# A change to a kernel

A Trainium2 kernel in raw Bass. Each change is traced through the code before it is run; then its result is given, and at the end why.

## The kernel

This version passes the check below. Parts that the changes do not touch are left out, as marked.

~~~python
import math
from collections import namedtuple
from contextlib import ExitStack, contextmanager
import concourse.bass as bass
from concourse import mybir
ACT = mybir.ActivationFunctionType
ALU = mybir.AluOpType
AXX = mybir.AxisListType.X
F32 = mybir.dt.float32
U8 = mybir.dt.uint8
B_ALL = 32
P = 128
NB = 8
GB = 4
NG = NB // GB
GT = GB * P
L = 77
# ... lines 18 to 21 left out
def sublayer(nc, names):
    with ExitStack() as ctx:
        sems = {}
        nums = []
        for n in names.split():
            h = ctx.enter_context(nc.semaphore(f"{n}_{nc.next_id()}"))
            sems[n] = h
            nums.append(h.num)
        yield namedtuple("Semaphores", sems)(**sems), ctx
        nums.sort()
        first = prev = nums[0]
        for v in nums[1:] + [None]:
            if v is None or v != prev + 1:
                nc.gpsimd.sem_clear(range(first, prev + 1))
                first = v
            prev = v
        nc.all_engine_barrier()
def bc(ap, shape):
    return ap.broadcast_to(shape)
def pe_transpose4(nc, tiles, bank, ident):
    for j, t in enumerate(tiles):
        ins = nc.tensor.transpose(bank[:, j * P:(j + 1) * P], t, ident)
    return ins
def dve_ln_stats(nc, dve, E, s, k, src):
    st, mv = E.ln_stats[k % 2], E.ln_mv[k % 2]
    for b in range(GB):
        ins = nc.vector.bn_stats(st[:, b, :], src[:, b, :])
    ins.then_inc(s.ln_stats, 1)
    dve.wait_ge(s.ln_stats, k + 1)
    for b in range(GB):
        ins = nc.vector.bn_aggr(mv[:, b, :], st[:, b, :])
    ins.then_inc(s.ln_var, 1)
def dve_ln_apply(nc, dve, E, s, k, src, dst, scale=None, shift=None):
    mv, rstd = E.ln_mv[k % 2], E.ln_rstd[k % 2]
    dve.wait_ge(s.ln_std, k + 1)
    nc.vector.reciprocal(rstd[:], E.ln_std[k % 2][:]).then_inc(s.ln_rstd, 1)
    dve.wait_ge(s.ln_rstd, k + 1)
    for b in range(GB):
        ins = nc.vector.tensor_scalar(dst[:, b, :], src[:, b, :], mv[:, b, 0:1], rstd[:, b:b + 1],
                                      ALU.subtract, ALU.mult)
    if scale is not None:
        ins.then_inc(s.ln_core, 1)
        dve.wait_ge(s.ln_core, 2 * k + 1)
        ins = nc.vector.tensor_tensor(dst, dst, bc(scale.unsqueeze(1), [P, GB, P]), ALU.mult)
        ins.then_inc(s.ln_core, 1)
        dve.wait_ge(s.ln_core, 2 * k + 2)
        ins = nc.vector.tensor_tensor(dst, dst, bc(shift.unsqueeze(1), [P, GB, P]), ALU.add)
    return ins
def dve_layernorm(nc, dve, E, s, k, src, dst, scale=None, shift=None):
    dve_ln_stats(nc, dve, E, s, k, src)
    return dve_ln_apply(nc, dve, E, s, k, src, dst, scale, shift)
def act_table(nc, E, func):
    nc.scalar.activation(E.act_warm[:], E.eps5[:], func)
def act_layernorm(nc, act, E, s, k):
# ... lines 76 to 81 stand in the diff
def alloc_common(nc, ctx, E):
    def t(n, s, d=F32):
        return ctx.enter_context(nc.sbuf_tensor(n, s, d))
    E.x = t("x_res", [P, NB, P]); E.r = t("r_res", [P, NB, P]); E.xt = t("x_T", [P, NB * P]); E.ctxT = t("ctx_T", [DC, NB, L])
    E.vmask8 = t("vmask8", [P, NB, L], U8); E.tmask8 = t("tmask8", [P, NB], U8)
    E.act_warm = t("act_warm", [P, 1])
    E.ln_stats = [t(f"ln_stats{i}", [P, GB, 6]) for i in range(2)]
    E.ln_mv = [t(f"ln_mv{i}", [P, GB, 2]) for i in range(2)]
    E.ln_std = [t(f"ln_std{i}", [P, GB]) for i in range(2)]
    E.ln_rstd = [t(f"ln_rstd{i}", [P, GB]) for i in range(2)]
    E.ps = ctx.enter_context(nc.psum_tensor("banks", [P, 8, 512], F32))
# ... lines 93 to 102 stand in the diff
    PB = 2
# ... lines 104 to 371 stand in the diff
    NJ = H * D // P
    CG = GB * L
    proj = [("k", g, j) for g in range(NG) for j in range(NJ)] + [("q", g, j) for g in range(NG) for j in range(NJ)] + \
           [("v", t, 0) for t in range(NB)]
    NU = len(proj)
    with sublayer(nc, "xt_ps xt u_ps ua ud vz pz rb s_ps mx sub ex sm rz nm pt_ps pt zt_ps zt o_ps res w_ld" + LN) as (s, ctx):
        sb = E.scratch(ctx)
        QT = sb("QT", [P, NJ, NB * P]); KT = sb("KT", [P, NJ, NB, 2, L]); VA = sb("VA", [P, NB, H * D])
        MX = sb("MX", [P, 2, H]); SM = sb("SM", [P, 3, H, L]); SU = sb("SU", [P, 2, H]); RZ = sb("RZ", [P, 2, H])
        PT = sb("PT", [P, 2, H, P]); ZT = sb("ZT", [P, 2, NJ * P])
        XB = E.r
        on_act = [u for u in range(NU) if u % 2 == 0]
        on_dve = [u for u in range(NU) if u % 2 == 1]
        def unit_out(u):
# ... lines 386 to 392 left out
        def done(eng, u):
            if u % 2 == 0:
                eng.wait_ge(s.ua, u // 2 + 1)
            else:
                eng.wait_ge(s.ud, u // 2 + 1)
        with nc.Block() as block:
            @block.sync
            def _(sp):
                for dst, src in prefetch:
                    sp.dma_start(dst, src).then_inc(s.w_ld, 16)
# ... lines 403 to 405 left out
            def _(pe):
                for g in range(NG):
                    pe_transpose4(nc, [E.x[:, g * GB + b, :] for b in range(GB)], PS[:, 4 + g, :], E.ident).then_inc(s.xt_ps, 1)
                for u, (kind, a, j) in enumerate(proj):
                    if u >= 4:
                        done(pe, u - 4)
                    if kind == "k":
                        nc.tensor.matmul(PS[:, u % 4, 0:CG], W.wk[:, j * P:(j + 1) * P],
                                         E.ctxT[:, a * GB:(a + 1) * GB, :].rearrange("c b l -> c (b l)"), start=True, stop=True).then_inc(s.u_ps, 1)
                    elif kind == "v":
                        nc.tensor.matmul(PS[0:L, u % 4, :], E.ctxT[:, a, :], W.wv, start=True, stop=True).then_inc(s.u_ps, 1)
                    else:
                        pe.wait_ge(s.xt, a + 1)
                        nc.tensor.matmul(PS[:, u % 4, :], W.wq[:, j * P:(j + 1) * P], E.xt[:, a * GT:(a + 1) * GT],
                                         start=True, stop=True).then_inc(s.u_ps, 1)
                for u in range(NU - 4, NU):
                    done(pe, u)
                def scores(t):
                    if t >= 2:
                        pe.wait_ge(s.sub, t - 1)
# ... lines 426 to 428 left out
                    ins.then_inc(s.s_ps, 1)
                def transposes(t):
                    pe.wait_ge(s.nm, t + 1)
                    for a in range(2):
                        k = 2 * t + a
                        if k >= 2:
                            pe.wait_ge(s.pt, k - 1)
                        for h in range(4):
                            ins = nc.tensor.transpose(PS[0:L, 4 + a, h * P:(h + 1) * P], SM[:, t % 3, 4 * a + h, :], E.ident)
                        ins.then_inc(s.pt_ps, 1)
                def mix(t):
                    if t >= 1:
                        pe.wait_ge(s.zt, t)
                    for a in range(2):
                        pe.wait_ge(s.pt, 2 * t + a + 1)
                        for h in range(4 * a, 4 * a + 4):
                            ins = nc.tensor.matmul(PS[h % 2 * D:(h % 2 + 1) * D, 6, h // 2 * P:(h // 2 + 1) * P], VA[:, t, h * D:(h + 1) * D],
                                                   PT[:, t % 2, h, :], start=True, stop=True)
                    ins.then_inc(s.zt_ps, 1)
                def project(t):
                    pe.wait_ge(s.zt, t + 1)
                    if t >= 1:
                        pe.wait_ge(s.res, t)
                    for j in range(NJ):
                        ins = nc.tensor.matmul(PS[:, 7, 0:P], ZT[:, t % 2, j * P:(j + 1) * P], W.wo[:, j, :], start=j == 0, stop=j == NJ - 1)
                    ins.then_inc(s.o_ps, 1)
# ... lines 455 to 464 left out
            def _(act):
                act_table(nc, E, ACT.Exp)
                for g in range(NG):
                    act.wait_ge(s.xt_ps, g + 1)
                    nc.scalar.copy(E.xt[:, g * GT:(g + 1) * GT], PS[:, 4 + g, :]).then_inc(s.xt, 1)
                for u in on_act:
                    act.wait_ge(s.u_ps, u + 1)
                    if proj[u][0] == "v":
                        act.wait_ge(s.vz, 1)
# ... lines 474 to 505 left out
            def _(dve):
# ... lines 507 to 515 left out
                for i in range(NB + 3):
                    if i < NB:
                        sc = PS[:, 2 * (i % 2):2 * (i % 2) + 2, 0:4 * L].rearrange("p a (h l) -> p a h l", l=L)
# ... lines 519 to 547 left out
def moe(nc, E, kind, coming=(), store=None):
    W, PS = E.w, E.ps
# ... lines 550 to 565 left out
    with sublayer(nc, "rm_stats rm_var rm_m2 rm_ms rm_std rm_rstd tn xt_ps xt cn cn_ps cn_row lg_ps lg m8 m8m rep sel sub ex "
                      "selx den rden wt wt_ps wtT_ps wtT b2_ps acc0 accb b1 "
                      "xo c_ld st h_ps act_done dve_h glu sig gs gl2 lin hid y_ps acc res" + LN) as (s, ctx):
        sb = E.scratch(ctx)
        TN = sb("TN", [P, NB, P]) if rms else None
# ... lines 571 to 576 left out
        T1 = sb("T1", [P, 2, GT]); T2 = sb("T2", [P, 2, GT]); T3 = sb("T3", [P, 2, GT])
        R = sb("R", [P, NB, P])
        CN = sb("CN", [P, NE]); CNR = sb("CNR", [P, NE]); HALF = sb("HALF", [P, P]) if kind == "gated" else None
        b1p = sb("b1p", [P, NE, 2]) if kind == "swiglu" else None
        src = TN if rms else E.x
        with nc.Block() as block:
# ... lines 583 to 681 left out
            def _(act):
# ... lines 683 to 689 left out
                for u, (e, g) in enumerate(units):
# ... lines 691 to 698 left out
                    if kind == "gelu":
                        for j in range(4):
                            act.wait_ge(s.h_ps, first[u] + j + 1)
                            ins = nc.scalar.activation(HT[:, u % 2, j, :], PS[:, (first[u] + j) % 4, :], ACT.Gelu,
                                                       bias=W.b1[:, e, j:j + 1]).then_inc(s.act_done, 1)
# ... lines 704 to 740 left out
            def _(dve):
                if rms:
                    for g in range(NG):
                        st, mv = E.ln_stats[g], E.ln_mv[g]
# ... lines 745 to 901 left out
def l1_attn(nc, E):
    W, PS = E.w, E.ps
    H, D = 16, 8
    with sublayer(nc, "xt_ps xt qk_ps v_ps neg pos ex q v kv_ps kvm ks kvd n_ps den rz zn zt_ps zt o_ps rb res" + LN) as (s, ctx):
        sb = E.scratch(ctx)
        NEGP = sb("NEG", [P, 2 * NG, GT]); Q = sb("Q", [P, 2 * NG, GT])
        V = sb("V", [P, NB, P + 1])
        KVD = sb("KVD", [P, 2, P + H]); KS = sb("KS", [P, NB]); DEN = sb("DEN", [P, 2, H]); RZ = sb("RZ", [P, 2, H])
        ZN = sb("ZN", [P, 2, P]); ZT = sb("ZT", [P, 2, P]); R = E.r
# ... lines 911 to 940 left out
                def project(t):
                    pe.wait_ge(s.zn, t + 1)
                    if t >= 2:
                        pe.wait_ge(s.res, t - 1)
                    else:
                        pe.wait_ge(s.q, 2 * NG)
                    nc.tensor.transpose(PS[:, 4 + t % 2, 0:P], ZN[:, t % 2, :], E.ident).then_inc(s.zt_ps, 1)
                    pe.wait_ge(s.zt, t + 1)
                    o = PS[:, 4 + t % 2, P:2 * P]
                    nc.tensor.matmul(o, ZT[:, t % 2, :], W.wo, start=True, stop=True).then_inc(s.o_ps, 1)
# ... lines 951 to 999 left out
                def normalise(t):
                    dve.wait_ge(s.n_ps, t + 1)
                    n = PS[:, 2 + t % 2, :]
                    nc.vector.tensor_scalar(DEN[:, t % 2, :], n[:, P:P + H], 1e-6, None, ALU.add).then_inc(s.den, 1)
                    dve.wait_ge(s.den, t + 1)
                    nc.vector.reciprocal(RZ[:, t % 2, :], DEN[:, t % 2, :]).then_inc(s.rz, 1)
                    dve.wait_ge(s.rz, t + 1)
                    if t >= 2:
                        dve.wait_ge(s.zt_ps, t - 1)
                    nc.vector.tensor_tensor(ZN[:, t % 2, :].rearrange("p (h d) -> p h d", d=D), n[:, 0:P].rearrange("p (h d) -> p h d", d=D),
                                            bc(RZ[:, t % 2, :].unsqueeze(2), [P, H, D]), ALU.mult).then_inc(s.zn, 1)
# ... lines 1011 to 1028 left out
def xattn16(nc, E):
    W, PS = E.w, E.ps
    H, D = 16, 8
    CG = GB * L
    S = P + D
    with sublayer(nc, "xt_ps xt q_ps q k_ps k v_ps v vz vb pz kd rb s_ps mx sub ex sm rz nm pt_ps pt zt_ps zt o_ps res" + LN) as (s, ctx):
        sb = E.scratch(ctx)
        QT = sb("QT", [P, NG, GT]); KT = sb("KT", [P, NB, L]); VA = sb("VA", [L, NB, P]); VB = sb("VB", [P, 2, H * S])
        KD = sb("KD", [P, 2, H, L]); MX = sb("MX", [P, 2, H]); SM = sb("SM", [P, 3, H, L])
        PT = sb("PT", [P, 2, H, P]); SU = sb("SU", [P, 2, H]); RZ = sb("RZ", [P, 2, H]); ZT = sb("ZT", [P, 2, P])
# ... lines 1039 to 1096 left out
                def project(t):
                    pe.wait_ge(s.zt, t + 1)
                    nc.tensor.matmul(PS[:, 6 + t % 2, P:2 * P], ZT[:, t % 2, :], W.wo, start=True, stop=True).then_inc(s.o_ps, 1)
# ... lines 1100 to 1207 left out
def gla(nc, E):
    W, PS = E.w, E.ps
    H, D, C = 16, 64, 64
    HD = H * D
    NJ = HD // P
# ... lines 1213 to 1220 left out
    with sublayer(nc, "xt_ps xt xn zero pair gb u eg lg la lm sq qc kc ssq ssm lss rn qn kn v0 v1 exs kqd rt dece dec qt kt qdt at s1 oe ot res" + LN) as (s, ctx):
        sb = E.scratch(ctx)
        XN = sb("XN", [P, NB, P])
# ... lines 1224 to 1421 left out
                        nc.vector.tensor_copy((QN if n == "Q" else KN)[:, p], pr).then_inc(s.qc if n == "Q" else s.kc, 1)
# ... lines 1423 to 1461 left out
def ffn(nc, E, post_norm=False):
    W, PS = E.w, E.ps
    NH = 4
    with sublayer(nc, "xn xt_ps xt h_ps hid y_ps xr res po pr" + LN) as (s, ctx):
        sb = E.scratch(ctx)
        XN = sb("XN", [P, NB, P]); HT = sb("HT", [P, NG, NH, GT]); R = sb("R", [P, NB, P])
# ... lines 1468 to 1527 left out
def l2_xattn_in(nc, E, prefetch=(), stores=None, coming=()):
    W, PS = E.w, E.ps
    H, D, TOP = 4, 32, 32
    CG = GB * L
    NRD = TOP // 8
    with sublayer(nc, "xt_ps xt q_ps q k_ps k v_ps v xn tm mb s_ps sc m8 wk sub ex ne nx exn den rden wh aw att at_ps at c_ps ct f_ps f x1 x2 mk bf w_ld st_x c_ld st" + LN) as (s, ctx):
        sb = E.scratch(ctx)
        U = sb("U", [P, NB, P]); FO = sb("FO", [P, NB, 2 * P])
        vmask = sb("vmask", [P, NB, L]); tmask = sb("tmask", [P, NB])
        QT = sb("QT", [P, NG, GT]); KT = sb("KT", [P, NB, L]); V = sb("V", [L, NB, P]); XN = sb("XN", [P, NB, P])
        MB = sb("MB", [P, NB, L]); TM = sb("TM", [P, NB])
        SC = sb("SC", [P, NG, H, GB, L]); WK = sb("WK", [P, H, GB, L]); M8 = sb("M8", [P, NG, NRD, H, GB, 8])
# ... lines 1540 to 1542 left out
        with nc.Block() as block:
# ... lines 1544 to 1630 left out
            def _(dve):
# ... lines 1632 to 1664 left out
                for g in range(NG):
# ... lines 1666 to 1668 left out
                    for r in range(NRD):
                        src = SC[:, g] if r == 0 else WK[:]
# ... lines 1671 to 1697 left out
def s4d_kernel(nc, E, k_dram, prefetch=()):
    W = E.w
    N = 64
# ... lines 1701 to 1703 left out
        sb = E.scratch(ctx)
# ... lines 1705 to 1707 left out
        NR_ = sb("NR", [P, N]); NI = sb("NI", [P, N]); T = [sb(f"T{i}", [P, N]) for i in range(8)]
# ... lines 1709 to 1822 left out
def s4d_conv(nc, E, k_dram, u_dram, y_dram, prefetch):
    PS = E.ps
    DCH = 16
    NCH = P // DCH
    with sublayer(nc, "u_ld t_ld0 t_ld1 ur_ps ur y_ps y y_st w_ld") as (s, ctx):
        sb = E.scratch(ctx)
        U = sb("U", [P, B_ALL, P]); Y = sb("Y", [P, B_ALL, P]); T = sb("T", [P, 2, DCH, P]); UR = sb("UR", [P, B_ALL, P])
        t_ld = [s.t_ld0, s.t_ld1]
        with nc.Block() as block:
            @block.sync
            def _(sp):
                sp.dma_start(U[:], u_dram).then_inc(s.u_ld, 16)
                for c in range(NCH):
                    if c >= 2:
                        sp.wait_ge(s.y_ps, c - 1)
                    src = k_dram[c * DCH:(c + 1) * DCH, :]
# ... lines 1839 to 1880 left out
    ffn(nc, E, post_norm=True)
def l3_attn(nc, E):
    W = E.w
    PS = E.ps
    with sublayer(nc, "xt_ps xt qk_ps qk v_ps v s_ps mx sub ex pt_ps pt z_ps rz zn res" + LN) as (s, ctx):
        sb = E.scratch(ctx)
        QT = sb("QT", [P, 2, GT]); KT = sb("KT", [P, 2, GT]); VA = sb("VA", [P, 2, GB, P + 1])
        nmax = sb("nmax", [P, 2, GB]); SM = sb("SM", [P, 2, GB, P]); PT = sb("PT", [P, 2, GB, P])
        rz = sb("rz", [P, 2, GB]); R = sb("R", [P, NB, P])
        with nc.Block() as block:
# ... lines 1891 to 1938 left out
            def _(dve):
# ... lines 1940 to 1944 left out
                for g in range(NG):
                    sc = PS[:, g, :].rearrange("p (b k) -> p b k", b=GB)
# ... lines 1947 to 1978 left out
        E.weights[layer] = namedtuple("Weights", w)(**w)
    return todo
def load_block(nc, todo):
    with sublayer(nc, "ld_sp ld_act") as (s, ctx):
        with nc.Block() as block:
# ... lines 1984 to 1991 left out
            def _(act):
                part = todo[1::2]
                for dst, src in part:
                    act.dma_start(dst, src).then_inc(s.ld_act, 16)
# ... lines 1996 to 1999 left out
        E = Environment()
        E.weights = {}
# ... lines 2002 to 2017 left out
        E.ident, E.ones_row, E.eps5, E.eps6, E.one = c["ident"], c["ones_row"], c["eps5"], c["eps6"], c["one"]
        E.ln2_20, E.headmask, E.flip = c["ln2_20"], c["headmask"], c["flip"]
# ... lines 2020 to 2077 left out
                run("l3_attn", l3_attn)
                run("l3_xattn", l3_xattn)
                run("l3_ffn", l3_ffn, coming=inputs(bass.ds((i * NB + NB) % B_ALL, NB)),
                    store=[out[:, bass.ds(i * NB + g * GB, GB)] for g in range(NG)])
def layout(i):
    import numpy as np
    col = lambda v: v.reshape(-1, 1)
    row = lambda v: v.reshape(1, -1)
    rep = lambda v: np.broadcast_to(v.reshape(1, -1), (P, v.size))
    split = lambda w: w.reshape(w.shape[0] // P, P, w.shape[1]).transpose(1, 0, 2)
    esplit = lambda w: w.reshape(w.shape[0], w.shape[1] // P, P, w.shape[2]).transpose(2, 0, 1, 3)
    d = {}
    def put(layer, **arrays):
        for k, a in arrays.items():
            d[f"{layer}__{k}"] = a
# ... lines 2093 to 2113 stand in the diff
    put("l0_ffn", scale=rep(g("norm_scale")), gw=g("gate_w"), gb=rep(g("gate_b")),
        w1=g("mlp1_w").reshape(8, P, 256, 2).transpose(1, 0, 3, 2), b1=g("mlp1_b").reshape(8, 2, P, 2).transpose(2, 0, 3, 1),
        w2=esplit(g("mlp2_w")), b2=g("mlp2_b"))
    g = lambda n: i["L1_attn_" + n]
    put("l1_attn", wq=g("Wq").T, wk=g("Wk").T, wv=g("Wv").T, wo=g("Wo").T, bq=col(g("bq")), bk=row(g("bk")), bv=rep(g("bv")), bo=rep(g("bo")))
    g = lambda n: i["L1_xattn_" + n]
    put("l1_xattn", wq=g("w_q"), wk=g("w_k"), wv=g("w_v"), wo=g("w_o"), bq=col(g("b_q")), bk=col(g("b_k")), bv=rep(g("b_v")), bo=rep(g("b_o")))
    g = lambda n: i["L1_ffn_" + n]
    put("l1_ffn", gw=np.concatenate([g("router_w"), g("shared_gate_w")], 1), w1=g("w1").transpose(1, 0, 2), w2=g("w2").transpose(1, 0, 2),
        sgu=g("shared_gate_up"), sd=g("shared_down"))
    g = lambda n: i["L2_attn_" + n]
    put("l2_attn", wq=g("Wq"), wk=g("Wk"), wv=g("Wv"), wg=g("Wg"), bg=rep(g("bg")), wo=split(g("Wo")), ln1w=rep(g("ln1_w")), ln1b=rep(g("ln1_b")),
        ln2w=rep(g("ln2_w")), ln2b=rep(g("ln2_b")), fw1=g("W1"), fb1=g("b1").reshape(4, P).T, fw2=split(g("W2")), fb2=rep(g("b2")))
    g = lambda n: i["L2_xattn_" + n]
# ... lines 2128 to 2183 left out
~~~

## The check

Each version is built for the chip and then run in the instruction-level simulator with its race detector on. The run must end, and the outputs must be finite and agree with the reference within bounds. A version can fail by a data race, a semaphore race, a deadlock, NaN or inf, wrong values, a read of memory that it has not written, or a refusal by the build. The simulator fills memory that was never written with NaN and refuses most reads of bytes that still belong to an earlier tile.

## Change 1, to the kernel above

~~~diff
--- before.py
+++ after.py
@@ -76,6 +76,18 @@
     act.wait_ge(s.ln_var, k + 1)
     nc.scalar.activation(E.ln_std[k % 2][:], E.ln_mv[k % 2][:, :, 1], ACT.Sqrt,
                          bias=E.eps5[:]).then_inc(s.ln_std, 1)
+def act_rstd(nc, act, E, s, k):
+    act.wait_ge(s.ln_var, k + 1)
+    nc.scalar.activation(E.ln_std[k % 2][:], E.ln_mv[k % 2][:, :, 1], ACT.Ln, bias=E.eps5[:]).then_inc(s.ln_std, 1)
+    act.wait_ge(s.ln_std, k + 1)
+    nc.scalar.activation(E.ln_rstd[k % 2][:], E.ln_std[k % 2][:], ACT.Exp, scale=-0.5).then_inc(s.ln_rstd, 1)
+def dve_ln_scale(nc, dve, E, s, k, src, dst):
+    mv, rstd = E.ln_mv[k % 2], E.ln_rstd[k % 2]
+    dve.wait_ge(s.ln_rstd, k + 1)
+    for b in range(GB):
+        ins = nc.vector.tensor_scalar(dst[:, b, :], src[:, b, :], mv[:, b, 0:1], rstd[:, b:b + 1], ALU.subtract, ALU.mult)
+    return ins
+EXP_LN = "natural_log_exp_and_others"
 LN = " ln_stats ln_var ln_std ln_rstd ln_core"
 def grp(x, g):
     return x[:, g * GB:(g + 1) * GB, :]
@@ -93,10 +105,12 @@
     def scratch(c):
         return lambda n, s: c.enter_context(nc.sbuf_tensor(f"{n}_{nc.next_id()}", s, F32))
     E.scratch = scratch
+BF16 = mybir.dt.bfloat16
 def l0_attn(nc, E):
     W, PS = E.w, E.ps
     H, D, DV, VK = 32, 32, 8, 16
     K = P + VK
+    S = DV + 1
     NJ = H * D // P
     NR = H // 8
     N = NB * NR
@@ -104,268 +118,292 @@
     NP = NB // PB
     PTOK = PB * P
     NPR = PB * NR
-    NU = 2 * NJ
-    NPROD = NU + 1
-    S = P + DV
+    HALVES = NB * 2
     SCALE = float(D) ** -0.5
-    with sublayer(nc, "xt_ps xt u_ps rotB rot v vz kz kb_even kb_odd vp s_ps ms mx nx ex rz nm pt_ps pt zt_ps zt o_ps res" + LN) as (s, ctx):
+    TAKE = [["X"], ["K0", "Q0"], ["K1"], ["Q1", "V"], ["K2"], ["Q2"], ["K3"], ["Q3"]]
+    FIRST = ["X", "K0", "Q0", "V", "K1", "Q1", "K2", "Q2", "K3", "Q3"]
+    def due(n):
+        return [(item, n // NPR + 1) for item in TAKE[n % NPR]] if n // NPR + 1 < NP else []
+    with sublayer(nc, "cst vkc one xt_ps xt kq_ps raw flip0 flip1 cosm sinm rot v_ps v s_ps mx sub ex pt_ps pt z_ps rz zn zt_ps zt o_ps res" + LN) as (s, ctx):
         sb = E.scratch(ctx)
-        QT = sb("QT", [P, 2, NJ, PTOK]); KT = sb("KT", [P, 2, NJ, PB, P]); KB = sb("KB", [P, 2, NJ // 2, 4, P])
-        RA = sb("RA", [P, 2, PTOK]); RB = sb("RB", [P, 2, PTOK])
-        VA = sb("VA", [P, 2, PB, H * DV]); VP = sb("VP", [P, 2, 16 * S])
-        SM = sb("SM", [P, 3, 8, K]); SV = sb("SV", [P, 2, 8, VK]); MX = sb("MX", [P, 2, 8]); NX = sb("NX", [P, 2, 8])
-        SU = sb("SU", [P, 2, 8]); RZ = sb("RZ", [P, 2, 8])
-        PT = sb("PT", [P, 2, 9, P]); ZT = sb("ZT", [P, 2, P])
+        XT = sb("XT", [P, 2, PTOK])
+        QT = sb("QT", [P, 2, NJ, PTOK]); KT = sb("KT", [P, 2, NJ, PB, K])
+        RAW = sb("RAW", [P, 2, 2, 2, PTOK]); FL = sb("FL", [P, 2, 2, 2, PTOK])
+        VA = sb("VA", [P, 2, PB, H, S])
+        SM = sb("SM", [P, 3, 9, P]); MX = sb("MX", [P, 2, 4, 2])
+        PT = sb("PT", [P, 2, 9, P])
+        RZ = sb("RZ", [P, 2, 2, 8]); ZN = sb("ZN", [P, 2, 2, 8, DV]); ZT = sb("ZT", [P, 2, P])
+        MASK = ctx.enter_context(nc.sbuf_tensor(f"maskb_{nc.next_id()}", [P, 2, K], BF16))
+        IDB = ctx.enter_context(nc.sbuf_tensor(f"identb_{nc.next_id()}", [P, P], BF16))
         R = E.r
-        kb = lambda m: s.kb_odd if m % 2 else s.kb_even
-        def pieces(n):
-            p, i = n // NPR + 1, n % NPR
-            return [(p, u) for u in range(NPROD * i // NPR, NPROD * (i + 1) // NPR)] if p < NP else []
-        FIRST = [(0, u) for u in range(NPROD)]
-        def piece_read(eng, p, u):
-            if u == 0:
-                eng.wait_ge(s.v, p + 1)
+        flips = (s.flip0, s.flip1)
+        order = [(item, 0) for item in FIRST]
+        for n in range(N + 2):
+            if n >= 2:
+                order += [("T0", n - 2), ("T1", n - 2), ("T2", n - 2)]
+            order += due(n)
+        place = {item: k for k, item in enumerate(order)}
+        def ring(item, n):
+            return PS[:, 4 + place[item, n] % 2, :]
+        def ring_free(pe, item, n):
+            k = place[item, n] - 2
+            if k < 0:
+                return
+            before, m = order[k]
+            if before[0] == "T":
+                pe.wait_ge(s.pt, 3 * m + int(before[1]) + 1)
+            elif before == "X":
+                pe.wait_ge(s.xt, m + 1)
+            elif before == "V":
+                pe.wait_ge(s.v, m + 1)
             else:
-                eng.wait_ge(s.rotB, NU * p + u)
+                pe.wait_ge(s.raw, 8 * m + 2 * int(before[1]) + (before[0] == "Q") + 1)
+        def z_of(m):
+            return PS[:, 6 + m % 2, 0:2 * 8 * S].rearrange("p (r h e) -> p r h e", r=2, e=S)
+        def zt_of(m):
+            return PS[:, 6 + m % 2, 256:256 + P]
+        def o_of(t):
+            return PS[:, 7, 384:384 + P]
         with nc.Block() as block:
             @block.tensor
             def _(pe):
-                for g in range(NG):
-                    pe_transpose4(nc, [E.x[:, g * GB + b, :] for b in range(GB)], PS[:, 6 + g, :], E.ident).then_inc(s.xt_ps, 1)
-                def produce(p, u):
-                    k = NPROD * p + u
-                    bank = PS[:, 2 + k % 2, :]
-                    if k >= 2:
-                        piece_read(pe, (k - 2) // NPROD, (k - 2) % NPROD)
-                    pe.wait_ge(s.xt, p * PB // GB + 1)
-                    xt = E.xt[:, p * PTOK:(p + 1) * PTOK]
-                    if u == 0:
+                def produce(item, p):
+                    bank = ring(item, p)
+                    ring_free(pe, item, p)
+                    if item == "X":
                         for b in range(PB):
-                            ins = nc.tensor.matmul(bank[:, b * 256:(b + 1) * 256], xt[:, b * P:(b + 1) * P], W.wv, start=True, stop=True)
+                            ins = nc.tensor.transpose(bank[:, b * P:(b + 1) * P], E.x[:, p * PB + b, :], E.ident)
+                        ins.then_inc(s.xt_ps, 1)
+                    elif item == "V":
+                        for b in range(PB):
+                            ins = nc.tensor.matmul(bank[:, b * 256:(b + 1) * 256], XT[:, p % 2, b * P:(b + 1) * P], W.wv, start=True, stop=True)
+                        ins.then_inc(s.v_ps, 1)
                     else:
-                        j = (u - 1) % NJ
-                        for c, w in enumerate((W.wk, W.wkf) if u <= NJ else (W.wq, W.wqf)):
-                            ins = nc.tensor.matmul(bank[:, c * PTOK:(c + 1) * PTOK], w[:, j * P:(j + 1) * P], xt, start=True, stop=True)
-                    ins.then_inc(s.u_ps, 1)
+                        if item == "K0":
+                            pe.wait_ge(s.xt, p + 1)
+                        w = W.wk if item[0] == "K" else W.wq
+                        for jj in range(2):
+                            j = 2 * int(item[1]) + jj
+                            ins = nc.tensor.matmul(bank[:, jj * PTOK:(jj + 1) * PTOK], w[:, j * P:(j + 1) * P], XT[:, p % 2, :], start=True, stop=True)
+                        ins.then_inc(s.kq_ps, 1)
                 def scores(n):
                     p, t, r = n // NPR, n // NR, n % NR
                     b = t % PB
-                    pe.wait_ge(s.rot, NU * p + NJ + (2 * r + 2 if b == 0 else NJ))
-                    if n % 2 == 0:
-                        pe.wait_ge(kb(n // 2), 64 * (n // 4 + 1))
+                    if b == 0:
+                        pe.wait_ge(s.rot, 2 * (NR * p + r + 1))
                     if n >= 1:
-                        pe.wait_ge(s.ms, n)
+                        pe.wait_ge(s.sub, n)
+                    for i in range(4):
+                        nc.tensor.matmul(PS[:, i, 0:2 * K], IDB[:], MASK[:].rearrange("p a k -> p (a k)"), start=True, stop=False)
                     for jj in range(2):
                         j = 2 * r + jj
-                        nc.tensor.matmul(PS[:, jj, :], QT[:, p % 2, j, b * P:(b + 1) * P],
-                                         KB[:, n // 2 % 2, j % 4].rearrange("p i k -> p (i k)"), start=True, stop=True)
-                    if n == 0:
-                        pe.wait_ge(s.xt, NG)
-                    if n % NR == NR - 1 and t:
-                        pe.wait_ge(s.res, t)
-                    for jj in range(2):
-                        j = 2 * r + jj
-                        ins = nc.tensor.matmul(PS[:, 7, jj * 64:(jj + 1) * 64], QT[:, p % 2, j, b * P:(b + 1) * P], W.vk[:, j, :], start=True, stop=True)
+                        for i in range(4):
+                            ins = nc.tensor.matmul(PS[:, i, jj * K:(jj + 1) * K], QT[32 * i:32 * (i + 1), p % 2, j, b * P:(b + 1) * P],
+                                                   KT[32 * i:32 * (i + 1), p % 2, j, b, :], start=False, stop=jj == 1)
                     ins.then_inc(s.s_ps, 1)
-                def mix(n, between):
-                    r, p = n % NR, n % 2
-                    z = PS[:, 6, 0:P]
-                    half = lambda c: [nc.tensor.matmul(z, VP[:, n // 2 % 2, (8 * p + h) * P:(8 * p + h + 1) * P], PT[:, p, h, :],
-                                                       start=p == 0 and h == 0, stop=False) for h in range(4 * c, 4 * c + 4)]
-                    pe.wait_ge(s.nm, n + 1)
-                    for c in range(3):
-                        if c == 2:
-                            for p_, u in between:
-                                produce(p_, u)
-                        k = 3 * n + c
-                        if k >= 2:
-                            pe.wait_ge(s.pt, k - 1)
-                        if c < 2:
-                            for i in range(4):
-                                ins = nc.tensor.transpose(PS[:, 4 + k % 2, i * P:(i + 1) * P], SM[:, n % 3, 4 * c + i, 0:P], E.ident)
+                def weights_T(n, c):
+                    item = f"T{c}"
+                    if c == 0:
+                        pe.wait_ge(s.ex, n + 1)
+                    ring_free(pe, item, n)
+                    for q in range(3):
+                        ins = nc.tensor.transpose(ring(item, n)[:, q * P:(q + 1) * P], SM[:, n % 3, 3 * c + q, :], E.ident)
+                    ins.then_inc(s.pt_ps, 1)
+                def mix(n, c):
+                    r, t, m = n % NR, n // NR, n // 2
+                    p, b = t // PB, t % PB
+                    z = z_of(m)
+                    pe.wait_ge(s.pt, 3 * n + c + 1)
+                    if c == 0:
+                        if n % NPR == 0:
+                            pe.wait_ge(s.v, p + 1)
+                        if n % 2 == 0 and m >= 2:
+                            pe.wait_ge(s.zt, m - 1)
+                            if m % 2:
+                                pe.wait_ge(s.res, m // 2)
+                    for q in range(3):
+                        h = 3 * c + q - 1
+                        if h < 0:
+                            ins = nc.tensor.matmul(z[:, r % 2].rearrange("p h e -> p (h e)"), PT[:, n % 2, 0, :], W.vv[:, r, :], start=True, stop=False)
                         else:
-                            if p == 0:
-                                pe.wait_ge(s.vp, n // 2 + 1)
-                                if n >= 2:
-                                    pe.wait_ge(s.zt, n // 2)
-                            half(0)
-                            ins = nc.tensor.transpose(PS[:, 4 + k % 2, 0:P], SV[:, p].rearrange("p h k -> p (h k)"), E.ident)
-                        ins.then_inc(s.pt_ps, 1)
-                    pe.wait_ge(s.pt, 3 * n + 2)
-                    half(1)
-                    pe.wait_ge(s.pt, 3 * n + 3)
-                    nc.tensor.matmul(z, W.vv[:, r, :], PT[:, p, 8, :], start=False, stop=p == 1).then_inc(s.zt_ps, 1)
+                            ins = nc.tensor.matmul(z[:, r % 2, h, :], PT[:, n % 2, h + 1, :], VA[:, p % 2, b, 8 * r + h, :], start=False, stop=h == 7)
+                    if c == 2:
+                        ins.then_inc(s.z_ps, 1)
+                def out_T(m):
+                    pe.wait_ge(s.zn, m + 1)
+                    nc.tensor.transpose(zt_of(m), ZN[:, m % 2].rearrange("p r h e -> p (r h e)"), E.ident).then_inc(s.zt_ps, 1)
                 def project(t):
                     pe.wait_ge(s.zt, 2 * t + 2)
-                    if t < NB - 1:
-                        pe.wait_ge(s.ms, NR * (t + 1) + 3)
                     for c in range(2):
-                        ins = nc.tensor.matmul(PS[:, 7, 256:256 + P], ZT[:, c, :], W.wo[:, c, :], start=c == 0, stop=c == 1)
+                        ins = nc.tensor.matmul(o_of(t), ZT[:, c, :], W.wo[:, c, :], start=c == 0, stop=c == 1)
                     ins.then_inc(s.o_ps, 1)
-                for p, u in FIRST:
-                    produce(p, u)
-                for n in range(N + 3):
+                pe.wait_ge(s.cst, 1)
+                pe.wait_ge(s.vkc, 2)
+                for item in FIRST:
+                    produce(item, 0)
+                for n in range(N + 4):
                     if n < N:
                         scores(n)
-                    if n < 2:
-                        for p, u in pieces(n):
-                            produce(p, u)
-                    elif n < N + 2:
-                        mix(n - 2, pieces(n) if n < N else [])
-                    if n >= 3 and (n - 3) % NR == NR - 1:
-                        project((n - 3) // NR)
+                    live = 2 <= n < N + 2
+                    if live:
+                        weights_T(n - 2, 0)
+                        weights_T(n - 2, 1)
+                    if n >= 4 and n % 2 == 0:
+                        out_T((n - 4) // 2)
+                    if live:
+                        mix(n - 2, 0)
+                        weights_T(n - 2, 2)
+                        mix(n - 2, 1)
+                    for item, p in due(n):
+                        produce(item, p)
+                    if live:
+                        mix(n - 2, 2)
+                    if n >= 7 and (n - 7) % NR == 0:
+                        project((n - 7) // NR)
             @block.sync
             def _(sp):
-                sp.wait_ge(s.kz, 1)
-                for m in range(2 * NB):
-                    t, c = m // 2, m % 2
-                    sp.wait_ge(s.rot, t // PB * NU + (NJ // 2 if c == 0 and t % PB == 0 else NJ))
-                    if m >= 2:
-                        sp.wait_ge(s.s_ps, 2 * m - 2)
+                for q in range(NP * NR):
+                    sp.wait_ge(s.raw, 2 * q + 2)
+                    if q >= 2:
+                        sp.wait_ge(s.rot, 2 * (q - 1))
                     for i in range(4):
-                        sp.dma_start(KB[D * i:D * (i + 1), m % 2, :, i, :],
-                                     KT[D * i:D * (i + 1), t // PB % 2, 4 * c:4 * c + 4, t % PB, :]).then_inc(kb(m), 16)
-                sp.wait_ge(s.kb_even, 64 * NB)
-                sp.wait_ge(s.kb_odd, 64 * NB)
+                        for o in range(2):
+                            a, b = D * i + 16 * o, D * i + 16 * (1 - o)
+                            sp.dma_start(FL[a:a + 16, q % 2], RAW[b:b + 16, q % 2]).then_inc(flips[q % 2], 16)
+                for f in flips:
+                    sp.wait_ge(f, 128 * (NP * NR // 2))
             @block.scalar
             def _(act):
-                act_table(nc, E, ACT.Exp)
-                for g in range(NG):
-                    act.wait_ge(s.xt_ps, g + 1)
-                    nc.scalar.copy(E.xt[:, g * GT:(g + 1) * GT], PS[:, 6 + g, :]).then_inc(s.xt, 1)
-                def values(m):
-                    t = m // 2
-                    act.wait_ge(s.v, t // PB + 1)
-                    nc.scalar.copy(VP[:, m % 2].rearrange("k (h s) -> k h s", s=S)[:, :, 0:DV],
-                                   VA[:, t // PB % 2, t % PB, (m % 2) * P:(m % 2 + 1) * P].rearrange("k (h d) -> k h d", d=DV)).then_inc(s.vp, 1)
-                def output(m):
-                    act.wait_ge(s.zt_ps, 2 * m + 2)
+                nc.scalar.preload_act_table_set(EXP_LN)
+                def take(item, p):
+                    if item == "V":
+                        return
+                    bank = ring(item, p)
+                    if item == "X":
+                        act.wait_ge(s.xt_ps, p + 1)
+                        if p >= 2:
+                            act.wait_ge(s.kq_ps, 8 * (p - 1))
+                            act.wait_ge(s.v_ps, p - 1)
+                        nc.scalar.copy(XT[:, p % 2, :], bank[:, 0:PTOK]).then_inc(s.xt, 1)
+                        return
+                    r, a = int(item[1]), int(item[0] == "Q")
+                    q = NR * p + r
+                    act.wait_ge(s.kq_ps, 2 * q + a + 1)
+                    if q >= 2:
+                        act.wait_ge(flips[q % 2], 128 * (q // 2))
+                        act.wait_ge(s.cosm, 2 * (q - 1))
+                    bias = W.bq if a else W.bk
+                    for jj in range(2):
+                        ins = nc.scalar.activation(RAW[:, q % 2, a, jj, :], bank[:, jj * PTOK:(jj + 1) * PTOK], ACT.Identity,
+                                                   bias=bias[:, 2 * r + jj:2 * r + jj + 1])
+                    ins.then_inc(s.raw, 1)
+                def out_copy(m):
+                    act.wait_ge(s.zt_ps, m + 1)
                     if m >= 2:
                         act.wait_ge(s.o_ps, m // 2)
-                    nc.scalar.copy(ZT[:, m % 2, :], PS[:, 6, 0:P]).then_inc(s.zt, 1)
-                act.wait_ge(s.vz, 1)
-                values(0)
-                values(1)
-                for e in range(N + 3):
-                    n = e - 2
-                    if 0 <= n < N:
-                        if n >= 2:
-                            act.wait_ge(s.zt_ps, n - 1)
+                    nc.scalar.copy(ZT[:, m % 2, :], zt_of(m)).then_inc(s.zt, 1)
+                for item in FIRST:
+                    take(item, 0)
+                for n in range(N + 8):
+                    live = 2 <= n < N + 2
+                    if live:
                         for c in range(3):
-                            k = 3 * n + c
+                            k = 3 * (n - 2) + c
                             act.wait_ge(s.pt_ps, k + 1)
-                            if c < 2:
-                                nc.scalar.copy(PT[:, n % 2, 4 * c:4 * c + 4, :].rearrange("p h q -> p (h q)"), PS[:, 4 + k % 2, :]).then_inc(s.pt, 1)
-                            else:
-                                nc.scalar.copy(PT[:, n % 2, 8, :], PS[:, 4 + k % 2, 0:P]).then_inc(s.pt, 1)
-                            if c == 0 and n and n % 2 == 0:
-                                output(n // 2 - 1)
-                    elif n == N:
-                        output(n // 2 - 1)
-                    if e < N:
-                        act.wait_ge(s.nx, e + 1)
-                        if e >= 2:
-                            act.wait_ge(s.rz, e - 1)
-                        for h in range(8):
-                            ins = nc.scalar.activation(SM[:, e % 3, h, :], SM[:, e % 3, h, :], ACT.Exp, scale=SCALE,
-                                                       bias=NX[:, e % 2, h:h + 1], accum_out=SU[:, e % 2, h:h + 1])
-                        ins.then_inc(s.ex, 1)
-                    if e == N - 1:
-                        act_layernorm(nc, act, E, s, 0)
-                    if n and n % 2 == 0 and 0 < n < N and n // 2 + 1 < 2 * NB:
-                        values(n // 2 + 1)
-                act_layernorm(nc, act, E, s, 1)
+                            if c == 0 and n >= 4:
+                                act.wait_ge(s.z_ps, n - 3)
+                            nc.scalar.copy(PT[:, n % 2, 3 * c:3 * c + 3, :].rearrange("p h q -> p (h q)"), ring(f"T{c}", n - 2)[:, 0:3 * P]).then_inc(s.pt, 1)
+                            if c == 1 and n >= 4 and n % 2 == 0:
+                                out_copy((n - 4) // 2)
+                    elif n >= 4 and n % 2 == 0 and (n - 4) // 2 < HALVES:
+                        out_copy((n - 4) // 2)
+                    for item, p in due(n):
+                        take(item, p)
+                    if n < N:
+                        act.wait_ge(s.sub, n + 1)
+                        nc.scalar.activation(SM[:, n % 3], SM[:, n % 3], ACT.Exp, scale=SCALE).then_inc(s.ex, 1)
+                    if n >= GB * NR + 6 and (n - GB * NR - 6) % (GB * NR) == 0:
+                        act_rstd(nc, act, E, s, (n - GB * NR - 6) // (GB * NR))
             @block.gpsimd
             def _(pool):
-                nc.gpsimd.memset(KB[:], 0.0).then_inc(s.kz, 1)
-                nc.gpsimd.memset(VP[:], 0.0).then_inc(s.vz, 1)
-                def rotate(p, u):
-                    if u == 0:
-                        return
-                    q = NU * p + u - 1
-                    if p >= 2 and u == 1:
+                for p in range(2):
+                    nc.gpsimd.tensor_copy(KT[:, p, :, :, P:K], bc(W.vk.unsqueeze(2), [P, NJ, PB, VK])).then_inc(s.vkc, 1)
+                nc.gpsimd.memset(VA[:, :, :, :, DV:S], 1.0).then_inc(s.one, 1)
+                for q in range(NP * NR):
+                    p, r = q // NR, q % NR
+                    pool.wait_ge(s.raw, 2 * q + 2)
+                    if p >= 2:
                         pool.wait_ge(s.s_ps, NPR * (p - 1))
-                    pool.wait_ge(s.rotB, q + 1)
-                    out = KT[:, p % 2, u - 1].rearrange("p b k -> p (b k)") if u <= NJ else QT[:, p % 2, u - 1 - NJ, :]
-                    nc.gpsimd.tensor_tensor(out, RA[:, q % 2, :], RB[:, q % 2, :], ALU.add).then_inc(s.rot, 1)
-                for p, u in FIRST:
-                    rotate(p, u)
-                for e in range(N + 1):
-                    n = e - 1
-                    if n >= 0:
-                        pool.wait_ge(s.rz, n + 1)
-                        nc.gpsimd.tensor_tensor(SM[:, n % 3, :, 0:P], SM[:, n % 3, :, 0:P], bc(RZ[:, n % 2, :].unsqueeze(2), [P, 8, P]), ALU.mult)
-                        if n >= 2:
-                            pool.wait_ge(s.pt_ps, 3 * (n - 1))
-                        nc.gpsimd.tensor_tensor(SV[:, n % 2], SM[:, n % 3, :, P:K], bc(RZ[:, n % 2, :].unsqueeze(2), [P, 8, VK]),
-                                                ALU.mult).then_inc(s.nm, 1)
-                    if e < N:
-                        for p, u in pieces(e):
-                            rotate(p, u)
+                    outs = (KT[:, p % 2, 2 * r:2 * r + 2].rearrange("p j b k -> p (j b) k")[:, :, 0:P],
+                            QT[:, p % 2, 2 * r:2 * r + 2].rearrange("p j (b q) -> p (j b) q", b=PB))
+                    for a in range(2):
+                        nc.gpsimd.tensor_tensor(outs[a], RAW[:, q % 2, a].rearrange("p j (b q) -> p (j b) q", b=PB),
+                                                bc(E.cos.unsqueeze(1), [P, 4, P]), ALU.mult).then_inc(s.cosm, 1)
+                    pool.wait_ge(s.cosm, 2 * q + 2)
+                    pool.wait_ge(s.sinm, q + 1)
+                    for a in range(2):
+                        nc.gpsimd.tensor_tensor(outs[a], outs[a], FL[:, q % 2, a].rearrange("p j (b q) -> p (j b) q", b=PB), ALU.add).then_inc(s.rot, 1)
             @block.vector
             def _(dve):
-                def read(p, u):
-                    k = NPROD * p + u
-                    bank = PS[:, 2 + k % 2, :]
-                    dve.wait_ge(s.u_ps, k + 1)
-                    if u == 0:
-                        if p >= 2:
-                            dve.wait_ge(s.vp, 2 * PB * (p - 1))
-                        nc.vector.tensor_tensor(VA[:, p % 2], bank.rearrange("p (b n) -> p b n", b=PB),
-                                                bc(W.bv.unsqueeze(1), [P, PB, H * DV]), ALU.add).then_inc(s.v, 1)
-                        return
-                    q, j = NU * p + u - 1, (u - 1) % NJ
-                    if q >= 2:
-                        dve.wait_ge(s.rot, q - 1)
-                    biases = (W.bk, W.bkf) if u <= NJ else (W.bq, W.bqf)
-                    for c, (buf, bb, table) in enumerate(zip((RA, RB), biases, (E.cos, E.sin))):
-                        ins = nc.vector.scalar_tensor_tensor(buf[:, q % 2, :].rearrange("p (b q) -> p b q", b=PB),
-                                                             bank[:, c * PTOK:(c + 1) * PTOK].rearrange("p (b q) -> p b q", b=PB), bb[:, j:j + 1],
-                                                             bc(table.unsqueeze(1), [P, PB, P]), ALU.add, ALU.mult)
-                    ins.then_inc(s.rotB, 1)
-                def reciprocal(n):
-                    dve.wait_ge(s.ex, n + 1)
-                    if n >= 2:
-                        dve.wait_ge(s.nm, n - 1)
-                    nc.vector.reciprocal(RZ[:, n % 2, :], SU[:, n % 2, :]).then_inc(s.rz, 1)
+                nc.vector.tensor_copy(MASK[:], bc(E.causal.unsqueeze(1), [P, 2, K]))
+                nc.vector.tensor_copy(IDB[:], E.ident).then_inc(s.cst, 1)
+                def values(p):
+                    dve.wait_ge(s.v_ps, p + 1)
+                    if p == 0:
+                        dve.wait_ge(s.one, 1)
+                    if p >= 2:
+                        dve.wait_ge(s.z_ps, NPR * (p - 1))
+                    nc.vector.tensor_tensor(VA[:, p % 2, :, :, 0:DV], ring("V", p).rearrange("p (b h d) -> p b h d", b=PB, d=DV),
+                                            bc(W.bv.rearrange("p (h d) -> p h d", d=DV).unsqueeze(1), [P, PB, H, DV]), ALU.add).then_inc(s.v, 1)
+                def turn(q):
+                    dve.wait_ge(flips[q % 2], 128 * (q // 2 + 1))
+                    f = FL[:, q % 2].rearrange("p a j (b q) -> p (a j b) q", b=PB)
+                    nc.vector.tensor_tensor(f, f, bc(E.sin.unsqueeze(1), [P, 8, P]), ALU.mult).then_inc(s.sinm, 1)
                 def softmax_in(n):
+                    sc = PS[:, 0:4, 0:2 * K].rearrange("p i (a k) -> p i a k", k=K)
+                    dve.wait_ge(s.s_ps, n + 1)
+                    nc.vector.tensor_reduce(MX[:, n % 2], sc, AXX, ALU.max).then_inc(s.mx, 1)
+                    dve.wait_ge(s.mx, n + 1)
                     if n >= 3:
                         dve.wait_ge(s.pt_ps, 3 * (n - 2))
-                        dve.wait_ge(s.nm, n - 2)
-                    dve.wait_ge(s.s_ps, n + 1)
-                    p = n % 2
-                    nc.vector.tensor_tensor(SM[:, n % 3, :, 0:P], PS[:, 0:2, :].rearrange("p a (i k) -> p (a i) k", k=P),
-                                            bc(E.causal[:, 0:P].unsqueeze(1), [P, 8, P]), ALU.add)
-                    nc.vector.tensor_tensor(SM[:, n % 3, :, P:K], PS[:, 7, 0:P].rearrange("p (h k) -> p h k", k=VK),
-                                            bc(E.causal[:, P:K].unsqueeze(1), [P, 8, VK]), ALU.add).then_inc(s.ms, 1)
-                    if n:
-                        reciprocal(n - 1)
-                    dve.wait_ge(s.ms, n + 1)
-                    nc.vector.tensor_reduce(MX[:, p, :], SM[:, n % 3], AXX, ALU.max).then_inc(s.mx, 1)
-                    dve.wait_ge(s.mx, n + 1)
-                    if n >= 2:
-                        dve.wait_ge(s.ex, n - 1)
-                    nc.vector.tensor_scalar(NX[:, p, :], MX[:, p, :], -SCALE, None, ALU.mult).then_inc(s.nx, 1)
-                for p, u in FIRST:
-                    read(p, u)
-                for n in range(N + 4):
-                    if n >= 4 and (n - 4) % NR == NR - 1:
-                        t = (n - 4) // NR
+                    nc.vector.tensor_tensor(SM[:, n % 3, 0, :].rearrange("p (i a k) -> p i a k", i=4, a=2), sc[:, :, :, P:K],
+                                            bc(MX[:, n % 2].unsqueeze(3), [P, 4, 2, VK]), ALU.subtract)
+                    nc.vector.tensor_tensor(SM[:, n % 3, 1:9, :].rearrange("p (i a) k -> p i a k", a=2), sc[:, :, :, 0:P],
+                                            bc(MX[:, n % 2].unsqueeze(3), [P, 4, 2, P]), ALU.subtract).then_inc(s.sub, 1)
+                def normalise(m):
+                    z = z_of(m)
+                    dve.wait_ge(s.z_ps, 2 * m + 2)
+                    nc.vector.reciprocal(RZ[:, m % 2], z[:, :, :, DV]).then_inc(s.rz, 1)
+                    dve.wait_ge(s.rz, m + 1)
+                    if m >= 2:
+                        dve.wait_ge(s.zt_ps, m - 1)
+                    nc.vector.tensor_tensor(ZN[:, m % 2], z[:, :, :, 0:DV], bc(RZ[:, m % 2].unsqueeze(3), [P, 2, 8, DV]), ALU.mult).then_inc(s.zn, 1)
+                values(0)
+                for r in range(NR):
+                    turn(r)
+                for n in range(N + 8):
+                    if n >= 8 and n % NR == 0:
+                        t = n // NR - 2
                         dve.wait_ge(s.o_ps, t + 1)
-                        nc.vector.tensor_tensor(R[:, t, :], PS[:, 7, 256:256 + P], E.x[:, t, :], ALU.add).then_inc(s.res, 1)
+                        nc.vector.tensor_tensor(R[:, t, :], o_of(t), E.x[:, t, :], ALU.add).then_inc(s.res, 1)
                     if n < N:
                         softmax_in(n)
-                        for p, u in pieces(n):
-                            read(p, u)
-                    if n == N:
-                        reciprocal(n - 1)
-                    if n == NR * GB + NPR:
-                        dve.wait_ge(s.res, GB)
-                        dve_ln_stats(nc, dve, E, s, 0, grp(R, 0))
-                    if n == N + 1:
-                        dve_ln_apply(nc, dve, E, s, 0, grp(R, 0), grp(E.x, 0))
-                dve.wait_ge(s.res, NB)
-                dve_layernorm(nc, dve, E, s, 1, grp(R, 1), grp(E.x, 1))
+                    for item, p in due(n):
+                        if item == "V":
+                            values(p)
+                    if n // NPR + 1 < NP and n % NPR in (3, 5, 6):
+                        turn(NR * (n // NPR + 1) + (3, 5, 6).index(n % NPR))
+                    if n >= NPR and n // NPR < NP and n % NPR == 0:
+                        turn(NR * (n // NPR) + 3)
+                    if n >= 3 and (n - 3) % 2 == 0 and (n - 3) // 2 < HALVES:
+                        normalise((n - 3) // 2)
+                    if n >= GB * NR + 4 and (n - GB * NR - 4) % (GB * NR) == 0:
+                        g = (n - GB * NR - 4) // (GB * NR)
+                        dve.wait_ge(s.res, GB * (g + 1))
+                        dve_ln_stats(nc, dve, E, s, g, grp(R, g))
+                    if n >= GB * NR + 7 and (n - GB * NR - 7) % (GB * NR) == 0:
+                        g = (n - GB * NR - 7) // (GB * NR)
+                        dve_ln_scale(nc, dve, E, s, g, grp(R, g), grp(E.x, g))
 def l0_xattn(nc, E, prefetch=()):
     W, PS = E.w, E.ps
     H, D = 8, 64
@@ -2093,21 +2131,18 @@
     g = lambda n: i["L0_attn_" + n]
     l0 = {}
     for n in "QK":
-        w, b = g("W_" + n).transpose(1, 0, 2), g("b_" + n)
-        l0["w" + n.lower()] = w.reshape(P, 1024)
-        l0["w" + n.lower() + "f"] = w.reshape(P, 32, 2, 16)[:, :, ::-1].reshape(P, 1024)
-        l0["b" + n.lower()] = b.reshape(8, P).T
-        l0["b" + n.lower() + "f"] = b.reshape(32, 2, 16)[:, ::-1].reshape(8, P).T
-    vv = np.zeros((8, 16, 4, 16, 8), np.float32)
-    v = g("virtual_v").reshape(16, 4, 8, 8)
-    vk = np.zeros((4, 32, 8, 4, 16), np.float32)
+        l0["w" + n.lower()] = g("W_" + n).transpose(1, 0, 2).reshape(P, 1024)
+        l0["b" + n.lower()] = g("b_" + n).reshape(8, P).T
+    heads = np.array([8 * r + 4 * a + h for r in range(4) for h in range(4) for a in range(2)])
+    perm = (heads[:, None] * 8 + np.arange(8)[None]).reshape(-1)
+    vk = g("virtual_k").reshape(16, 8, 4, 32).transpose(2, 3, 1, 0)
+    v = g("virtual_v")[:, :, 0].reshape(16, 32, 8)[:, heads].reshape(16, 4, 8, 8)
+    vv = np.zeros((8, 16, 4, 8, 9), np.float32)
     for h in range(8):
-        for r in range(4):
-            vv[h, :, r, 8 * (r % 2) + h, :] = v[:, r, h, :]
-    for h in range(4):
-        vk[h, :, :, h, :] = g("virtual_k").reshape(16, 8, 4, 32)[:, :, h].transpose(2, 1, 0)
-    put("l0_attn", **l0, wv=g("W_V")[:, :, 0].T, bv=rep(g("b_V")), wo=split(g("W_O")[:, 0, :]),
-        vk=vk.reshape(P, 8, 64), vv=vv.reshape(P, 4, P))
+        vv[h, :, :, h, 0:8] = v[:, :, h]
+        vv[h, :, :, h, 8] = 1.0
+    put("l0_attn", **l0, wv=g("W_V")[:, :, 0].T[:, perm], bv=rep(g("b_V").reshape(-1)[perm]), wo=split(g("W_O")[:, 0, :][perm]),
+        vk=vk.reshape(P, 8, 16), vv=vv.reshape(P, 4, 72))
     g = lambda n: i["L0_xattn_" + n]
     put("l0_xattn", wq=g("Wq"), wk=g("Wk"), wv=g("Wv"), wo=split(g("Wo")), bo=rep(g("bo")))
     g = lambda n: i["L0_ffn_" + n]
~~~

### Trace

1. Hunks in order.
   - New helpers `act_rstd`, which computes rstd as Exp(-0.5·Ln(var+eps)), and `dve_ln_scale`, and `EXP_LN`.
   - `BF16`, and `S = 9`.
   - `l0_attn` rewritten. Scores go to PS banks 0-3, a ring uses banks 4/5, and z, zt and o use banks 6/7. Buffers are XT, QT, KT, RAW, FL, VA, SM, MX, PT, RZ, ZN, ZT, MASK and IDB. New semaphores include `flip0`/`flip1`, `raw`, `cosm` and `sinm`.
   - `layout` drops `wkf`, `wqf` and their biases, and permutes heads in `wv`, `bv`, `wo` and `vv`. `vk` becomes [P,8,16] and `vv` [P,4,72].

2. Head order. `scores` puts head 4j+i, with j = 2r+jj, in bank i at columns jj*K, so head 8r+4a+i. SM blocks use "(i a)", index 2i+a. `heads` lists `8*r+4*a+h` with h outer and a inner, which is the same order. VA columns, `bv` and `wo` all use `perm`. SM block 0 is (2i+a)*16+k, and the rows of `vv` are h*16+k. Column 8 holds 1.0, and VA column 8 is set by `memset(..., 1.0)`, so z[...,8] is the full denominator. ZN is 64·(r%2)+8h+e, and chunk c = m%2 matches `split`. The values agree.

3. Is the half flip right? `a = D*i+16*o`, `b = D*i+16*(1-o)` copies the other 16 dims of the same head, as the removed `[:, :, ::-1]` did. RAW already holds the bias, which covers `bkf`. Then cos·RAW + sin·FL.

4. Written bits in banks 0-3. The mask matmul has `start=True` over 288 columns, and head matmuls with `start=False` add at 0:144 and 144:288. Each bank gets one row tile i, so different row tiles never share a bank. Start partitions 0/32/64/96 are the legal ones in the Trainium skill's tensor engine page. Both mask operands are bf16 and both head operands fp32. A mask of -inf would give 0·inf = NaN, but the definition of `E.causal` is left out; a finite one works.

5. Written bits in banks 6/7. Each half's first matmul covers all 72 columns with `start=True`, and the eight heads add 9 columns each. The second half's start clears the bank's bits, not its data, per the PSUM page, and the first half is finished. Does a transpose or `project` fall inside an open group? `out_T(m)` precedes `mix(n-2,0)` and targets the other bank; `project` follows `mix(n-2,2)`. Neither does.

6. Collisions in bank 7. mix for m=3 (n=6, iteration 8) waits `zt>=2` and `res>=1`. Project(0) ran at iteration 7 after `zt>=2`, so the copy of zt(1) was over. DVE's read of o(0) is covered by `res`. For m=15, `res>=7` covers o(6). For bank 6, m=2 waits `zt>=1`. `out_T` waits `zn`, which follows both DVE reads of z. Each access has an order.

7. Ring. Places: X,K0,Q0,V,K1,Q1,K2,Q2,K3,Q3 = 0..9, X of p=1 = 10, then K0 and Q0. PE issues T0,T1,T2,due per iteration, as `order` lists them. `ring_free` waits `pt` 3m+c+1, `xt` m+1, `v` m+1, or `raw` 8m+2r+a+1. ACT takes K before Q for every r, so the `raw` counts match. V is read by DVE, which increments `v`.

8. Scores cadence. `scores(n)` waits `sub>=n`; `softmax_in(n)` waits `s_ps>=n+1`. SM slot n%3 waits `pt_ps>=3(n-2)`, which is all three transposes of n-3. The PT copy at iteration n waits `z_ps>=n-3`, which is mix(n-4) of the same slot. Both SM subtracts finish before ACT's Exp through `sub` on the second.

9. RAW/FL. For q=2, ACT waits `flip0>=128` and `cosm>=2`; sync waits `raw>=6` and `rot>=2`. For q=15, `flip1>=896`, `cosm>=28`, `rot>=28`. Could two q share a flip semaphore in flight? `rot` of q-2 comes after `sinm` of q-2, and that after DVE's full `flips` wait, so no partial count is consumed. The final wait is 128*8 = 1024, and the eight q of each parity give that.

10. KT/QT. Pool at p=2 waits `s_ps>=8`, at p=3 `>=16`, protecting the slot. Scores(8) needs `rot>=10`, meaning q=4, turned at DVE n=3. Scores(11) needs `rot>=16`, meaning q=7, turned at n=8. Virtual columns are written before `vkc` reaches 2, which PE awaits. XT at p=2 waits `kq_ps>=8` and `v_ps>=1`. VA at p=2 waits `z_ps>=8`.

11. Cycles. K3 of p=1 (q=7) at ACT n=6 needs `cosm>=12`, so Pool must have finished q=4, which DVE turned at n=3. q=10 at ACT n=12 needs Pool's q=8 multiply: `s_ps>=8` and turn(7) at n=8. q=14 at n=20 needs q=12: `s_ps>=16` and turn(11) at n=16. DVE's normalise(0) at n=3 needs mix(1,2), behind Q1 and V; those need T1 and T2 copies only. DVE n=8 waits `o_ps>=1` from PE iteration 7, whose inputs are `zn>=2` (DVE n=5) and out_copy(1) (ACT n=6). No cycle is found.

12. Tails. out_T(15) at n=34, project(7) at n=35 (last of N+4=36), residual 7 at DVE n=36, stats at 20 and 36, rstd at 22 and 38, scale at 23 and 39 of 40 trips. Every count is reached. Group 0 of `E.x` is rewritten at n=23; PE transposed its last part, p=1, at n=0.

13. Legality. Each DVE op has at most one PSUM tensor input, Pool touches no PSUM, and tensor operands have at most three free dims, apart from the VA memset, whose leading dims merge. Scratch falls from about 100 KB to about 84 KB per partition. The set in `EXP_LN` holds exp and ln, per the ScalarE page. The implementation of `preload_act_table_set` is not printed. The loader's shapes for the new arrays are also left out.

14. Weighing. No fault follows from the printed lines. The riskiest access is o in bank 7 shared with z of odd m, closed by `pe.wait_ge(s.res, m // 2)`; next is FL reuse, closed by `sp.wait_ge(s.rot, 2 * (q - 1))`. Remaining doubt lies in the unseen mask value and builder call. The forecast is a pass.

Verdict before the run: it passes the check (chance of passing: 79 in 100).

### Result

The version passed the check. It also gave the right result on a Trainium2 chip.

## Why change 1 passed

A near version failed with a semaphore race:

~~~text
SemaphoreRace: PE (I-664) waits for semaphore $130 cst_616 >= 3, which can be met by Pool (I-2769) (incremented it to 1), Pool (I-2770) (incremented it to 2), Pool (I-2771) (incremented it to 3) and also by Pool (I-2769) (incremented it to 1), Pool (I-2770) (incremented it to 2), DVE (I-2896) (incremented it to 4): on hardware the wait may pass after either.
~~~

From that version to this one (the hunks that bear on the fault; 2 others are left out):

~~~diff
--- before.py
+++ after.py
@@ -125,5 +125,5 @@
     def due(n):
         return [(item, n // NPR + 1) for item in TAKE[n % NPR]] if n // NPR + 1 < NP else []
-    with sublayer(nc, "cst xt_ps xt kq_ps raw flip0 flip1 cosm sinm rot v_ps v s_ps mx sub ex pt_ps pt z_ps rz zn zt_ps zt o_ps res" + LN) as (s, ctx):
+    with sublayer(nc, "cst vkc one xt_ps xt kq_ps raw flip0 flip1 cosm sinm rot v_ps v s_ps mx sub ex pt_ps pt z_ps rz zn zt_ps zt o_ps res" + LN) as (s, ctx):
         sb = E.scratch(ctx)
         XT = sb("XT", [P, 2, PTOK])
@@ -238,5 +238,6 @@
                         ins = nc.tensor.matmul(o_of(t), ZT[:, c, :], W.wo[:, c, :], start=c == 0, stop=c == 1)
                     ins.then_inc(s.o_ps, 1)
-                pe.wait_ge(s.cst, 3)
+                pe.wait_ge(s.cst, 1)
+                pe.wait_ge(s.vkc, 2)
                 for item in FIRST:
                     produce(item, 0)
@@ -327,6 +328,6 @@
             def _(pool):
                 for p in range(2):
-                    nc.gpsimd.tensor_copy(KT[:, p, :, :, P:K], bc(W.vk.unsqueeze(2), [P, NJ, PB, VK])).then_inc(s.cst, 1)
-                nc.gpsimd.memset(VA[:, :, :, :, DV:S], 1.0).then_inc(s.cst, 1)
+                    nc.gpsimd.tensor_copy(KT[:, p, :, :, P:K], bc(W.vk.unsqueeze(2), [P, NJ, PB, VK])).then_inc(s.vkc, 1)
+                nc.gpsimd.memset(VA[:, :, :, :, DV:S], 1.0).then_inc(s.one, 1)
                 for q in range(NP * NR):
                     p, r = q // NR, q % NR
@@ -334,6 +335,4 @@
                     if p >= 2:
                         pool.wait_ge(s.s_ps, NPR * (p - 1))
-                    if q == 0:
-                        pool.wait_ge(s.cst, 3)
                     outs = (KT[:, p % 2, 2 * r:2 * r + 2].rearrange("p j b k -> p (j b) k")[:, :, 0:P],
                             QT[:, p % 2, 2 * r:2 * r + 2].rearrange("p j (b q) -> p (j b) q", b=PB))
@@ -351,4 +350,6 @@
                 def values(p):
                     dve.wait_ge(s.v_ps, p + 1)
+                    if p == 0:
+                        dve.wait_ge(s.one, 1)
                     if p >= 2:
                         dve.wait_ge(s.z_ps, NPR * (p - 1))
~~~

In this version each start-up semaphore has one engine that increments it. The IDB copy on DVE raises `cst`, both Pool copies of `W.vk` raise `vkc`, and Pool's `memset(VA[...], 1.0)` raises `one`. PE waits `pe.wait_ge(s.cst, 1)` and `pe.wait_ge(s.vkc, 2)`. DVE waits `dve.wait_ge(s.one, 1)` in `values(0)`; its `v` increment then carries the ones column to PE's mix. No wait can be met by a different set of increments.

The near version put three Pool increments and one DVE increment on `cst`, four in all, while PE waited for 3. The message gives both sets: I-2769, I-2770, I-2771, or I-2769, I-2770 and DVE I-2896. The first leaves `IDB` possibly unfinished, and MASK before it. The second leaves the third Pool instruction, likely the VA memset, possibly unfinished. Pool's removed `pool.wait_ge(s.cst, 3)` had the same ambiguity, though the message names only PE. The deciding rule is in the message: different increments can meet one wait. The two hunks left out are not needed to explain it.

The trace in hindsight. The forecast was right, but no step examined the near fault. Step 10 covers `vkc`; the `cst` wait for IDB and MASK and the `one` wait for VA's last column go unchecked, and step 2 states only the value 1.0. Step 4 is false in "Each bank gets one row tile i": the mask matmul with `IDB[:]` uses all 128 rows in every bank 0-3, and only the head matmuls are confined to row tile i. The recounted semaphore values, iterations and scratch totals (100,096 to 83,968 bytes) hold. Steps 4 and 13 rested on left-out lines for `E.causal`, the loader and `preload_act_table_set`. The pass and the chip result settle these for this check's inputs.

To carry over. When start-up writes from several engines are gated by semaphores, count all increments on each one: a wait below the total, with more than one engine incrementing by 1, does not show which writes have finished, unless each increment it does not count is ordered after the wait or after the increments it counts.
